# A change to a kernel

A Trainium2 kernel in Tile for eight cores. Each change is traced through the code before it is run; then its result is given, and at the end why.

## The inputs

From the reference program:

~~~python
kernel_name = 'mk_adaln_d1_jaxref_r4_b88a9c'
~~~

The reference program's inputs, by name, type and shape, before any split over the cores:

~~~text
L0_attn_x: bfloat16 [8, 512, 256]
L0_attn_in_proj_w: bfloat16 [1024, 256]
L0_attn_conv_w: bfloat16 [512, 4]
L0_attn_conv_b: bfloat16 [512]
L0_attn_x_proj_w: bfloat16 [48, 512]
L0_attn_dt_proj_w: bfloat16 [512, 16]
L0_attn_dt_proj_b: bfloat16 [512]
L0_attn_A_log: bfloat16 [512, 16]
L0_attn_D: bfloat16 [512]
L0_attn_out_proj_w: bfloat16 [256, 512]
L0_attn_ln1_w: bfloat16 [256]
L0_attn_ln1_b: bfloat16 [256]
L0_attn_ffn_w1: bfloat16 [512, 256]
L0_attn_ffn_b1: bfloat16 [512]
L0_attn_ffn_w2: bfloat16 [256, 512]
L0_attn_ffn_b2: bfloat16 [256]
L0_attn_ln2_w: bfloat16 [256]
L0_attn_ln2_b: bfloat16 [256]
L0_ffn_gate_w: bfloat16 [256, 8]
L0_ffn_gate_b: bfloat16 [8]
L0_ffn_w1: bfloat16 [8, 256, 1024]
L0_ffn_b1: bfloat16 [8, 1024]
L0_ffn_w2: bfloat16 [8, 1024, 256]
L0_ffn_b2: bfloat16 [8, 256]
L0_c: bfloat16 [8, 256]
L0_wmod: bfloat16 [256, 1536]
~~~

## The kernel

This version passes the check below. Parts that the changes do not touch are left out, as marked.

~~~python
from contextlib import ExitStack
import concourse.tile as tile
from concourse import bass, mybir
AF = mybir.ActivationFunctionType
ALU = mybir.AluOpType
F32 = mybir.dt.float32
BF = mybir.dt.bfloat16
I32 = mybir.dt.int32
U32 = mybir.dt.uint32
F16 = mybir.dt.float16
SW = 256
ET = mybir.EngineType
P = 128
L = 512
DM = 256
DI = 512
DS = 16
NE = 8
FF = 1024
CH = [(0, 256), (256, 256)]
STEP = 512
HC = 256
def input_shard_spec():
    ax = ("core_a", "core_b", "hbm")
    return {"L0_attn_x": (ax, None, None), "L0_c": (ax, None)}
def kernel(tc, ins, outs):
# ... lines 27 to 34 left out
    act, vec, pool, pe, sp = nc.scalar, nc.vector, nc.gpsimd, nc.tensor, nc.sync
    def rows(ap):
        return ap.rearrange("(r f) -> r f", f=P)
    with tc.sbuf_pool(name="const", bufs=1) as cp, \
         tc.tile_pool(name="dram", bufs=1, space=bass.MemoryType.DRAM) as dp, \
# ... lines 40 to 43 left out
        pp = prep.__enter__()
        prepsum = tc.psum_pool(name="prepsum", bufs=8)
        ppps = prepsum.__enter__()
        def pre(shape=(P, 512), dt=F32):
            return ppps.tile(list(shape), dt, name="pre", tag="pre")
        x_sb = [cp.tile([P, 2, DM], BF, name=f"x_sb{i}") for i in range(2)]
        cT = pp.tile([P, 2], BF, name="cT")
        wmA = pp.tile([P, 2, 512], BF, name="wmA")
        inw = pp.tile([P, 4, DM], BF, name="inw")
        inz = pp.tile([P, 4, DM], BF, name="inz")
        convw = pp.tile([P, 16], BF, name="convw")
        vecA = pp.tile([8, P], BF, name="vecA")
        vecB = pp.tile([12, P], BF, name="vecB")
        xpw = pp.tile([48, DI], BF, name="xpw")
        dtw = pp.tile([P, 4, DS], BF, name="dtw")
        alog = pp.tile([P, 4, DS], BF, name="alog")
        gatew = cp.tile([P, 2, NE], BF, name="gatew")
        gateb = cp.tile([P, NE], BF, name="gateb")
        fb2 = cp.tile([P, DM], BF, name="fb2")
        fb2r = cp.tile([1, DM], BF, name="fb2r")
        b1v = cp.tile([P, NE, P], BF, name="b1v")
        w1 = cp.tile([P, NE, 2, FF], BF, name="w1")
        w2 = cp.tile([P, NE, 8, DM], BF, name="w2")
        ident = cp.tile([P, P], BF, name="ident")
        e0 = cp.tile([P, P], BF, name="e0")
        ones = cp.tile([P, P], BF, name="ones")
        upper = cp.tile([P, P], BF, name="upper")
        iota = cp.tile([P, 512], F16, name="iota")
        iota8 = cp.tile([P, NE], F32, name="iota8")
        sel = cp.tile([P, NE + 2, SW], BF, name="sel")
        heT = cp.tile([P, 8, SW], BF, name="heT")
        hg = cp.tile([P, 2, SW], BF, name="hg")
        dA = [cp.tile([P, STEP], F32, name=f"dA{i}") for i in range(6)]
        nhalf = pp.tile([P, 2], F32, name="nhalf")
        st0 = pp.tile([P, 4, 6], F32, name="st0")
        mv0 = pp.tile([P, 4, 2], F32, name="mv0")
        rs0 = pp.tile([P, 2, 2], F32, name="rs0")
        xh = [pp.tile([P, 2, DM], BF, name=f"xh{i}") for i in range(2)]
        vTA = cp.tile([P, 8], F32, name="vTA")
        vTB = cp.tile([P, 12], F32, name="vTB")
        b30 = cp.tile([P, 4], F32, name="b30")
        c30 = cp.tile([P, 1], F32, name="c30")
        ci = cp.tile([1, 4], I32, name="ci")
        yTs = [cp.tile([P, 2, SW], BF, name=f"yTs{i}") for i in range(2)]
        eps = cp.tile([P, 2], F32, name="eps")
        b99 = cp.tile([P, 4], F32, name="b99")
        b1c = cp.tile([P, 4], BF, name="b1c")
        sc_bf = cp.tile([P, 2], BF, name="sc_bf")
        modA = pp.tile([P, 4], F32, name="modA")
        hT = [cp.tile([P, L], BF, name=f"hT{k}") for k in range(2)]
        dconv = pp.tile([P, 16, P], BF, name="dconv")
        WxT = pp.tile([P, 2, DI], BF, name="WxT")
        WzT = pp.tile([P, 2, DI], BF, name="WzT")
        xpT = pp.tile([P, 4, 48], BF, name="xpT")
        dtT = cp.tile([DS, DI], BF, name="dtT")
        xr = [pp.tile([P, L + 4], BF, name=f"xr{b}") for b in range(4)]
        xsT = [cp.tile([P, 4, HC], BF, name=f"xsT{c}") for c in range(2)]
        xdT = [cp.tile([48, HC], BF, name=f"xdT{c}") for c in range(2)]
        ygT = [cp.tile([P, L], BF, name=f"ygT{b}") for b in range(4)]
        cdram = dp.tile([DS, L], BF, name="cdram")
        CB = [cp.tile([P, DS, HC], BF, name=f"CB{c}", tag=f"CB{c}") for c in range(2)]
        Btok = [cp.tile([P, 2, DS], F32, name=f"Btok{c}") for c in range(2)]
        diagB = [[cp.tile([P, 8, P], BF, name=f"diagB{s}{h}") for h in range(2)] for s in range(4)]
        A = cp.tile([P, 4, DS], F32, name="A")
        dt = [[cp.tile([P, HC], F32, name=f"dt{c}{b}") for b in range(4)] for c in range(2)]
        uT = [[cp.tile([P, 2, P], BF, name=f"uT{c}{b}") for b in range(4)] for c in range(2)]
        diagD = cp.tile([P, 4, P], BF, name="diagD")
        outT = cp.tile([P, 4, DM], BF, name="outT")
        w1T = cp.tile([P, 2, DI], BF, name="w1T")
        w2T = cp.tile([P, 4, DM], BF, name="w2T")
        RT = cp.tile([P, 2, DM], BF, name="RT")
        G = cp.tile([P, DM], F32, name="G")
        gbr = cp.tile([P, DM], F32, name="gbr")
        cb1 = cp.tile([P, DM], F32, name="cb1")
        sbr = cp.tile([P, DM], F32, name="sbr")
        xB = cp.tile([P, 4, DM], F32, name="xB")
        hl = [cp.tile([P, DS], F32, name=f"hl{b}") for b in range(4)]
        outst = [cp.tile([P, 2, DM], BF, name=f"outst{i}") for i in range(2)]
        VB = {"D": 0, "ln1_w": 4, "ln1_b": 6, "ffn_b1": 8}
        def vcol(nm, i):
            if nm in VB:
                return vTB[:, VB[nm] + i:VB[nm] + i + 1]
            j = {"conv_b": 0, "dt_proj_b": 4}[nm] + i
            return vTA[:, j:j + 1]
        def cs(c):
            return slice(c * HC, (c + 1) * HC)
# ... lines 130 to 152 left out
        for tl in (gateb, fb2, b1v, e0, sel):
# ... lines 154 to 162 left out
        for tl in (heT, hg, *yTs):
            pool.memset(tl[:], 0.0)
        warm = pre()
        def warmup(n):
            for _ in range(n):
                pe.matmul(out=warm[:], lhsT=ident[:], rhs=ident[:].unsqueeze(1).to_broadcast([P, 4, P]),
                          start=True, stop=True)
        warmup(6)
        act.activation(out=sc_bf[:], in_=cT[:], func=AF.Silu)
        def trw(dst, src_, k, eng):
            pw = pre((P, DI), BF)
            for b in range(4):
                pe.transpose(out=pw[:, b * P:(b + 1) * P], in_=src_[:, b, k * P:(k + 1) * P], identity=ident[:])
            (eng.copy if eng is act else eng.tensor_copy)(out=dst[:, k, :], in_=pw[:])
        def mk_dconv(h):
            pool.affine_select(out=dconv[:, 8 * h:8 * h + 8, :],
                               in_=convw[:, 8 * h:8 * h + 8].unsqueeze(2).to_broadcast([P, 8, P]),
                               compare_op=ALU.is_equal, fill=0.0, base=0, pattern=[[0, 8], [-1, P]],
                               channel_multiplier=1)
        def ln0_stats(i):
            for s in range(2):
                vec.bn_stats(out=st0[:, 2 * i + s, :], in_=x_sb[i][:, s, :])
            for s in range(2):
                vec.bn_aggr(out=mv0[:, 2 * i + s, :], in_=st0[:, 2 * i + s, :])
            vec.tensor_scalar(out=rs0[:, i, :], in0=mv0[:, 2 * i:2 * i + 2, 1], scalar1=1e-5, scalar2=None, op0=ALU.add)
            pool.tensor_tensor(out=rs0[:, i, :], in0=rs0[:, i, :], in1=nhalf[:], op=ALU.pow)
        def ln0_norm(i):
            for s in range(2):
                vec.tensor_scalar(out=xh[i][:, s, :], in0=x_sb[i][:, s, :], scalar1=mv0[:, 2 * i + s, 0:1],
                                  scalar2=rs0[:, i, s:s + 1], op0=ALU.subtract, op1=ALU.mult)
        def mk_hT(c):
            pt = [pre((P, HC), BF) for _ in range(2)]
            for s in range(2):
                for k in range(2):
                    pe.transpose(out=pt[k][:, s * P:(s + 1) * P], in_=xh[c][:, s, k * P:(k + 1) * P], identity=ident[:])
            vec.tensor_scalar(out=hT[0][:, cs(c)], in0=pt[0][:], scalar1=modA[:, 0:1], scalar2=modA[:, 2:3],
                              op0=ALU.mult, op1=ALU.add)
            act.activation(out=hT[1][:, cs(c)], in_=pt[1][:], func=AF.Identity, scale=modA[:, 1:2], bias=modA[:, 3:4])
# ... lines 201 to 211 left out
        vec.tensor_scalar(out=modA[:, 0:2], in0=pm[:, 0:2], scalar1=1.0, scalar2=None, op0=ALU.add)
        vec.tensor_copy(out=modA[:, 2:4], in_=pm[:, 2:4])
        ln0_norm(0)
        def in_x(c):
            for b in range(4):
                px = pre((P, HC))
                for k in range(2):
                    pe.matmul(out=px[:], lhsT=WxT[:, k, b * P:(b + 1) * P], rhs=hT[k][:, cs(c)],
                              start=(k == 0), stop=(k == 1))
                if b % 2:
                    act.copy(out=xr[b][:, 3 + c * HC:3 + (c + 1) * HC], in_=px[:])
                else:
                    vec.tensor_copy(out=xr[b][:, 3 + c * HC:3 + (c + 1) * HC], in_=px[:])
        def conv(c):
            for b in range(4):
                px = pre((P, HC))
                for t in range(4):
                    pe.matmul(out=px[:], lhsT=dconv[:, 4 * b + t, :], rhs=xr[b][:, c * HC + t:(c + 1) * HC + t],
                              start=(t == 0), stop=(t == 3))
                act.activation(out=xsT[c][:, b, :], in_=px[:], func=AF.Silu, bias=vcol("conv_b", b))
# ... lines 232 to 246 left out
        def mk_diagB(s, h):
            pool.affine_select(out=diagB[s][h][:],
                               in_=Btok[s // 2][:, s % 2, 8 * h:8 * h + 8].unsqueeze(2).to_broadcast([P, 8, P]),
                               compare_op=ALU.is_equal, fill=0.0, base=0, pattern=[[0, 8], [-1, P]],
                               channel_multiplier=1)
# ... lines 252 to 266 left out
        vec.tensor_copy(out=vTA[:], in_=pvA[:])
        vec.tensor_scalar(out=b30[:], in0=vTA[:, 4:8], scalar1=-1.0, scalar2=30.0, op0=ALU.mult, op1=ALU.add)
# ... lines 269 to 273 left out
        vec.tensor_copy(out=xpT[:], in_=pxp[:])
# ... lines 275 to 279 left out
        vec.tensor_copy(out=dtT[:], in_=pdt[:])
# ... lines 281 to 286 left out
        for b in range(4):
# ... lines 288 to 292 left out
            if b == 0:
                m0 = pp.tile([P, HC], F32, name="m0")
# ... lines 295 to 299 left out
        vec.scalar_tensor_tensor(out=dt[0][0][:], in0=pd0[:], scalar=vcol("dt_proj_b", 0), in1=m0[:],
                                 op0=ALU.add, op1=ALU.max)
        u0 = pp.tile([P, HC], BF, name="u0")
        vec.tensor_tensor(out=u0[:], in0=dt[0][0][:], in1=xsT[0][:, 0, :], op=ALU.mult)
        vec.tensor_scalar(out=A[:], in0=A[:], scalar1=-1.0, scalar2=None, op0=ALU.mult)
# ... lines 305 to 307 left out
        vec.tensor_copy(out=uT[0][0][:], in_=pu0[:].rearrange("p (s d) -> p s d", s=2))
        def dt_path(alloc, wk, c, b, fast=False):
            pd = alloc((P, HC))
            pe.matmul(out=pd[:], lhsT=dtT[:, b * P:(b + 1) * P], rhs=xdT[c][0:DS, :], start=True, stop=True)
            m = wk.tile([P, HC], F32, name="spm", bufs=2)
# ... lines 313 to 320 left out
            u = wk.tile([P, HC], BF, name="u", bufs=1)
# ... lines 322 to 333 left out
        vec.tensor_copy(out=vTB[:], in_=pvB[:])
# ... lines 335 to 337 left out
        prep.__exit__(None, None, None)
        pbig = stack.enter_context(tc.psum_pool(name="big", bufs=3, reuse_waits="tile"))
        py = stack.enter_context(tc.psum_pool(name="py", bufs=1, reuse_waits="tile"))
        pps = stack.enter_context(tc.psum_pool(name="ps", bufs=4, reuse_waits="tile"))
        sc = stack.enter_context(tc.sbuf_pool(name="scan", bufs=4, reuse_waits="tile"))
        tail = [0]
        def ps(shape=(P, 512), dt=F32):
            if tail[0]:
                tail[0] += 1
                if tail[0] % 2:
                    return pbig.tile(list(shape), dt, name="big", tag="big")
            return pps.tile(list(shape), dt, name="ps", tag="ps")
        latep = tc.sbuf_pool(name="late", bufs=1, reuse_waits="tile")
        lp = latep.__enter__()
        outw = lp.tile([P, 2, DI], BF, name="outw")
        fw1 = lp.tile([P, 4, DM], BF, name="fw1")
        fw2 = lp.tile([P, 2, DI], BF, name="fw2")
        wmG = lp.tile([P, 2, 4, DM], BF, name="wmG")
        ln2bc = lp.tile([P, 2, DM], BF, name="ln2bc")
        gab = lp.tile([P, 2, DM], F32, name="gab")
        sg = lp.tile([P, 2, DM], F32, name="sg")
# ... lines 359 to 372 left out
        def late_prep():
            for src_, dst, nb, kb in ((outw, outT, 2, 4), (fw1, w1T, 4, 2), (fw2, w2T, 2, 4)):
                for k0 in range(0, kb, 2):
                    pw = ps((P, 2, nb * P), BF)
                    for k in range(2):
                        for b in range(nb):
                            pe.transpose(out=pw[:, k, b * P:(b + 1) * P], in_=src_[:, b, (k0 + k) * P:(k0 + k + 1) * P],
                                         identity=ident[:])
                    act.copy(out=dst[:, k0:k0 + 2, :], in_=pw[:])
                    yield
            pi = ps((P, P))
            pe.matmul(out=pi[:], lhsT=ones[:], rhs=upper[:], start=True, stop=True)
            for i in range(4):
                vec.tensor_scalar(out=iota[:, i * P:(i + 1) * P], in0=pi[:], scalar1=float(i * P), scalar2=None, op0=ALU.add)
            vec.tensor_scalar(out=iota8[:], in0=pi[:, 0:NE], scalar1=-1.0, scalar2=None, op0=ALU.add)
            vec.tensor_scalar(out=b99[:], in0=vTB[:, 8:12], scalar1=0.99, scalar2=None, op0=ALU.mult)
            vec.tensor_scalar(out=b1c[:], in0=vTB[:, 8:12], scalar1=0.01, scalar2=None, op0=ALU.mult)
            pr = ps((P, 2, DM))
            for k in range(2):
                for fb in range(4):
                    pe.matmul(out=pr[:, k, :], lhsT=fw1[:, fb, k * P:(k + 1) * P], rhs=w2T[:, fb, :],
                              start=(fb == 0), stop=(fb == 3))
            act.activation(out=RT[:], in_=pr[:], func=AF.Copy, scale=0.01)
            yield
            pr = ps((P, DM))
            for fb in range(4):
                pe.matmul(out=pr[:], lhsT=b1c[:, fb:fb + 1].to_broadcast([P, P]), rhs=w2T[:, fb, :],
                          start=(fb == 0), stop=(fb == 3))
            yield
            vec.tensor_tensor(out=fb2[0:1, :], in0=pr[0:1, :], in1=fb2r[:], op=ALU.add)
            pgs = []
            for i, j in enumerate(((0, 3), (1, 2))):
                pg = ps((P, 2, DM))
                for i2, jj in enumerate(j):
                    for k in range(2):
                        pe.matmul(out=pg[:, i2, :], lhsT=sc_bf[:, k:k + 1].to_broadcast([P, P]),
                                  rhs=wmG[:, k, jj, :], start=(k == 0), stop=(k == 1))
                pgs.append(pg)
            act.activation(out=gab[:], in_=pgs[0][:], func=AF.Abs)
            yield
            vec.tensor_scalar(out=sg[:], in0=pgs[0][:], scalar1=0.0, scalar2=2.0, op0=ALU.is_ge, op1=ALU.mult)
            act.copy(out=sbr[:], in_=pgs[1][:, 0, :])
            act.activation(out=cb1[:], in_=pgs[1][:, 1, :], func=AF.Identity, bias=1.0)
            yield
            vec.tensor_scalar(out=gab[:], in0=gab[:], scalar1=0.25, scalar2=None, op0=ALU.max)
            vec.scalar_tensor_tensor(out=gab[:], in0=sg[:], scalar=-1.0, in1=gab[:], op0=ALU.add, op1=ALU.mult)
            yield
            pool.tensor_copy(out=gbr[:], in_=gab[:, 1, :])
            pool.tensor_tensor(out=G[:], in0=gab[:, 0, :], in1=ln2bc[:, 0, :], op=ALU.mult)
            pool.tensor_tensor(out=gab[:, 0, :], in0=gab[:, 0, :], in1=ln2bc[:, 1, :], op=ALU.mult)
            for i in range(2):
                yield
                pool.tensor_tensor(out=xB[:, 2 * i:2 * i + 2, :], in0=x_sb[i][:],
                                   in1=gab[:, 0:1, :].to_broadcast([P, 2, DM]), op=ALU.add)
        steps = []
        for c, (t0, T) in enumerate(CH):
# ... lines 429 to 432 left out
        N = len(steps)
# ... lines 434 to 436 left out
        def dAv(i):
            T = CH[steps[i][0]][1]
            return dA[i % 6][:].rearrange("p (a t) -> p a t", t=T)
# ... lines 440 to 452 left out
        def dbx(i):
# ... lines 454 to 459 left out
            if i == n0 - 6:
                d0 = sc.tile([P, 4, DS], F32, name="d0", bufs=1)
# ... lines 462 to 466 left out
            if i >= n0 - 2 and (i + 2 - n0) % 8 == 0 and i + 2 < N:
                bb = (i + 2 - n0) // 8
                cg = sc.tile([P, DS], BF, name="cg", bufs=2)
                pool.tensor_tensor(out=cg[:], in0=cgs[1][:, bb, :], in1=hl[bb][:], op=ALU.mult)
                cgs[1, bb] = cg
            pb_ = pbig.tile([P, STEP], F32, name="big", tag="big")[:].rearrange("p (a t) -> p a t", t=T)
# ... lines 473 to 484 left out
        def scan(i):
            c, b, q = steps[i]
            T = CH[c][1]
            h = sc.tile([P, STEP], BF, name="h")[:].rearrange("p (a t) -> p a t", t=T)
            vec.tensor_tensor_scan(out=h.rearrange("p a t -> p (a t)"), data0=dA[i % 6][:],
                                   data1=pbs.pop(i).rearrange("p a t -> p (a t)"),
                                   initial=0.0, op0=ALU.mult, op1=ALU.add)
            hs[i] = h
        def hmul(i):
            if i < 0 or i >= N:
                return
            c, b, q = steps[i]
            t0, T = CH[c]
            ng = STEP // T
            h = hs.pop(i)
            if c + 1 < len(CH):
                act.copy(out=hl[b][:, ng * q:ng * q + ng], in_=h[:, :, T - 1])
            hc = sc.tile([P, STEP], BF, name="hc")[:].rearrange("p (a t) -> p a t", t=T)
            (vec if (c == 0 and i % 4 == 3) or i == N - 1 else pool).tensor_tensor(out=hc, in0=h, in1=CB[t0 // HC][:, ng * q:ng * q + ng, t0 % HC:t0 % HC + T], op=ALU.mult)
            hcs[i] = hc
        def ysum(i):
# ... lines 506 to 510 left out
            if q == 0:
                yps[b] = py.tile([P, HC], F32, name="yp")[:, 0:T]
# ... lines 513 to 518 left out
        def yg(i):
            c, b, q = steps[i]
            t0, T = CH[c]
            vec.tensor_tensor(out=ygT[b][:, t0:t0 + T], in0=yps[b], in1=ygT[b][:, t0:t0 + T], op=ALU.mult)
        def rstd(mv, k, sb):
            r_ = wp.tile([P, 2], F32, name="rstd")
            act.activation(out=r_[:, 0:sb], in_=mv[:, 0:sb, 1], func=AF.Ln, bias=eps[:, k:k + 1])
            act.activation(out=r_[:, 0:sb], in_=r_[:, 0:sb], func=AF.Exp, scale=-0.5)
            return r_
        def stats(src_, sb):
            st = wp.tile([P, 2, 6], F32, name="st")
            mv = wp.tile([P, 2, 2], F32, name="mv")
            for s2 in range(sb):
                vec.bn_stats(out=st[:, s2, :], in_=src_[:, s2, :])
            for s2 in range(sb):
                vec.bn_aggr(out=mv[:, s2, :], in_=st[:, s2, :])
            return mv
        units = {}
        def post(c):
# ... lines 538 to 552 left out
            xh1 = wp.tile([P, 2, DM], BF, name="xh1", tag="tmpB")
# ... lines 554 to 557 left out
            h1T = wp.tile([P, 2, HC], BF, name="h1T", tag="tmpB")
# ... lines 559 to 566 left out
            fT = wp.tile([P, 4, HC], BF, name="fT", tag="tmpA")
            for f2 in range(2):
# ... lines 569 to 574 left out
                for f in range(2):
                    fb = 2 * f2 + f
                    act.activation(out=fT[:, fb, 0:T], in_=pf[:, f, :], func=AF.Relu, scale=0.99, bias=b99[:, fb:fb + 1])
            yield
            pf2 = ps((P, sb, DM))
            for s2 in range(sb):
                sl = slice(s2 * P, (s2 + 1) * P)
# ... lines 582 to 589 left out
            x1 = wp.tile([P, 2, DM], F32, name="x1", bufs=2)
# ... lines 591 to 600 left out
            h3f = wp.tile([P, 2, DM], F32, name="h3f", tag="tmpA")
# ... lines 602 to 605 left out
            h3 = wp.tile([P, 2, DM], BF, name="h3", bufs=2)
            for s2 in range(sb):
                vec.scalar_tensor_tensor(out=h3[:, s2, :], in0=h3f[:, s2, :], scalar=r_[:, s2:s2 + 1], in1=sbr[:],
                                         op0=ALU.mult, op1=ALU.add)
            units[c] = [x1, h3, None]
            yield
        def moe(c):
            x1, h3, _ = units[c]
            h3T = wp.tile([P, 2, SW], BF, name="h3T")
            pt = ps((P, 2, SW), BF)
            for k in range(2):
                for s2 in range(2):
                    pe.transpose(out=pt[:, k, s2 * P:(s2 + 1) * P], in_=h3[:, s2, k * P:(k + 1) * P], identity=ident[:])
            act.copy(out=h3T[:], in_=pt[:])
            yield
            pl = ps((P, 2, NE))
            for s2 in range(2):
                pe.matmul(out=pl[:, s2, :], lhsT=e0[:], rhs=gateb[:], start=True, stop=False)
                for k in range(2):
                    pe.matmul(out=pl[:, s2, :], lhsT=h3T[:, k, s2 * P:(s2 + 1) * P], rhs=gatew[:, k, :],
                              start=False, stop=(k == 1))
            yield
            m8 = wp.tile([P, 2, 8], F32, name="m8")
            ix = wp.tile([P, 2, 8], U32, name="ix")
            oh = wp.tile([P, 2, 2, 2, NE], BF, name="oh")
            mx = wp.tile([P, 2, 2, NE], BF, name="mx")
# ... lines 632 to 649 left out
            cnt = wp.tile([1, 2, NE], I32, name="cnt")
            vec.tensor_scalar(out=cnt[:, 0, :], in0=pc[0:1, 4, :], scalar1=1.0, scalar2=None, op0=ALU.max)
            vec.tensor_copy(out=cnt[:, 1, :], in_=pc[0:1, 5, :])
            posm = wp.tile([P, 2, NE], F32, name="posm")
            vec.tensor_tensor(out=posm[:], in0=pc[:, 0:2, :], in1=mx[:, 0, :, :], op=ALU.mult)
            def mk_S(e):
                S = wp.tile([P, 2, SW], BF, name="S", bufs=2)
                for s2 in range(2):
                    vec.tensor_scalar(out=S[:, s2, :], in0=iota[:, 0:SW], scalar1=posm[:, s2, e:e + 1], scalar2=None,
                                      op0=ALU.is_equal)
                return S
            S = mk_S(0)
# ... lines 662 to 667 left out
            for e in (0, 4):
                pe.move_shape([pe.shape_register(e + i) for i in range(4)],
                              [((c1_, ne[e + i]), unit, unit, unit) for i in range(4)])
                pe.move_shape([pe.shape_register(8 + e + i) for i in range(4)],
                              [((c1_, ne[e + i]), (c256, c2_), unit, unit) for i in range(4)])
                act.move_shape([act.shape_register(e + i) for i in range(4)],
                               [((c1_, ne[e + i]), (c256, c2_), unit, unit) for i in range(4)])
            _, off = nc.values_load_multi_w_load_instructions(
                cnt[0:1, 1, :], engines=[ET.DVE], min_val=0, max_val=2 * SW,
                skip_runtime_bounds_check_because="offsets in the 512 assignments of 256 tokens")
            yT = wp.tile([P, 2, 3 * SW], BF, name="yT")
            S1 = wp.tile([P, 2, 2, 2 * SW], BF, name="S1")
            prod = wp.tile([P, 2, 2, NE], F32, name="prod")
            gk = wp.tile([P, 2, 2], F32, name="gk")
            ST = wp.tile([P, 4, SW], BF, name="ST")
            yt = wp.tile([P, 4, DM], BF, name="yt")
            fill[0] = 0
            for e in range(NE + 3):
                if 0 <= e - 3:
                    vec.tensor_copy(out=yT[:, :, bass.ds(off[e - 3], SW)], in_=yTs[(e - 3) % 2][:])
                if 0 <= e - 2 < NE:
                    e2 = e - 2
                    pr, pr2, ar = pe.shape_register(e2), pe.shape_register(8 + e2), act.shape_register(e2)
                    po = ps((P, 2, SW))
                    pe.matmul(out=po[:].shape_from_register(pr2), lhsT=b1v[:, e2, :],
# ... lines 693 to 698 left out
                if 0 <= e - 1 < NE:
                    e1 = e - 1
                    pr, pr2, ar = pe.shape_register(e1), pe.shape_register(8 + e1), act.shape_register(e1)
                    for f2 in range(4):
                        pf = ps((P, 2, SW))
                        pe.matmul(out=pf[:].shape_from_register(pr2), lhsT=b1v[:, e1, :],
                                  rhs=sel[:, 2 * f2:2 * f2 + 2, :].shape_from_register(pr2), start=True, stop=False)
                        for f in range(2):
                            fb = 2 * f2 + f
                            for k in range(2):
                                pe.matmul(out=pf[:, f, :].shape_from_register(pr), lhsT=w1[:, e1, k, fb * P:(fb + 1) * P],
                                          rhs=hg[:, k, :].shape_from_register(pr), start=False, stop=(f == 1 and k == 1))
                        act.activation(out=heT[:, 2 * f2:2 * f2 + 2, :].shape_from_register(ar),
                                       in_=pf[:].shape_from_register(ar), func=AF.Relu)
                if e < NE:
                    pr, ar = pe.shape_register(e), act.shape_register(e)
                    pg = ps((P, 2, SW))
                    for k in range(2):
                        for s2 in range(2):
# ... lines 718 to 720 left out
                    if e + 1 < NE:
                        S = mk_S(e + 1)
# ... lines 723 to 732 left out
                if e == 8:
                    pst = ps((P, 4, SW), BF)
                    for q in range(4):
                        for s2 in range(2):
                            pe.transpose(out=pst[:, q, s2 * P:(s2 + 1) * P], in_=S1[:, 0, s2, q * P:(q + 1) * P],
                                         identity=ident[:])
                    (vec.tensor_copy if tail[0] else act.copy)(out=ST[:], in_=pst[:])
                yield
            fill[0] = 1
            pk = ps((P, 4, DM), BF)
            for q in range(4):
                for dh in range(2):
                    pe.transpose(out=pk[:, q, dh * P:(dh + 1) * P], in_=yT[:, dh, q * P:(q + 1) * P], identity=ident[:])
            if tail[0]:
                vec.tensor_copy(out=yt[:, 0:2, :], in_=pk[:, 0:2, :])
            else:
                act.copy(out=yt[:, 0:2, :], in_=pk[:, 0:2, :])
            act.copy(out=yt[:, 2:4, :], in_=pk[:, 2:4, :])
            yield
            acc = ps((P, 2, DM))
            for s2 in range(2):
                for q in range(4):
                    pe.matmul(out=acc[:, s2, :], lhsT=ST[:, q, s2 * P:(s2 + 1) * P], rhs=yt[:, q, :],
                              start=(q == 0), stop=(q == 3))
            while not tail[0]:
                yield
            for s2 in range(2):
                fo = wp.tile([P, DM], F32, name="fo")
                vec.tensor_tensor(out=fo[:], in0=acc[:, s2, :], in1=gbr[:], op=ALU.mult)
                vec.tensor_tensor(out=outst[c][:, s2, :], in0=fo[:], in1=x1[:, s2, :], op=ALU.add)
            yield
        wp = None
        cregs = None
        def load_cregs():
            _, v = nc.values_load_multi_w_load_instructions(
                ci[0:1, :], engines=[ET.PE, ET.Activation], min_val=1, max_val=SW,
                skip_runtime_bounds_check_because="constants 1, 256 and 2 written by this kernel")
            return v
        def bg0():
            todo = [(0, b) for b in range(1, 4)] + [(1, b) for b in range(4)]
            live = []
            k = 0
            while todo or live:
                if todo and k % 3 == 0:
                    live.append(dt_path(ps, sc, *todo.pop(0)))
                live = [p for p in live if next(p, 0) is None]
                k += 1
                yield
        def bg1():
            for _ in range(12):
                yield
            for s in range(2, 4):
                for h in range(2):
                    mk_diagB(s, h)
                    yield
            yield from late_prep()
        def bg_post(c, after=None):
            yield from post(c)
        def bg_moe(c):
            while c not in units:
                yield
            yield from moe(c)
        def weave(lo, hi, *bgs):
            for i in range(lo, hi):
                dbx(i + 2)
                hmul(i - 1)
                last = ysum(i - 3)
                scan(i)
                if last:
                    yg(i - 3)
                for bg in bgs:
                    next(bg, None)
                exps(i + 4)
        def drain():
            hmul(N - 1)
            for i in (N - 3, N - 2):
                if ysum(i):
                    yg(i)
            if ysum(N - 1):
                yg(N - 1)
# ... lines 813 to 819 left out
        for _ in b1:
            pass
        latep.__exit__(None, None, None)
        wp = stack.enter_context(tc.sbuf_pool(name="work", bufs=1, reuse_waits="tile"))
        cregs = load_cregs()
        strm = [bg_post(0), bg_moe(0)]
        weave(n0 + 3, N, *strm)
        drain()
        tail[0] = 1
        strm = [bg_post(1), *strm, bg_moe(1)]
        live = True
        while live:
            live = False
            for s in strm:
                live = next(s, 0) != 0 or live
        order.__exit__(None, None, None)
        ev = [cp.tile([P, 8, 2 * DM], BF, name=f"ev{i}", tag=f"CB{i}") for i in range(2)]
# ... lines 837 to 839 left out
        with tc.collective(replica_groups=[list(range(8))], shared_outs=[ev[0][:], ev[1][:]], sems=3) as cc:
            for i, (dst, src_) in enumerate(parts):
                cc.remote_dma_broadcast_einops(dst, src_, remote_sem=cc.sems[i], repeat="R p f -> S p R f")
            for i, (dst, src_) in enumerate(parts):
                cc.wait_inc(cc.sems[i], 16, acquire=[dst])
                if i == 0:
                    for s in range(2):
# ... lines 847 to 851 left out
~~~

## The check

Each version is built for the chip and then run in the instruction-level simulator with its race detector on. The run must end, and the outputs must be finite and agree with the reference within bounds. A version can fail by a data race, a semaphore race, a deadlock, NaN or inf, wrong values, a read of memory that it has not written, or a refusal by the build. The simulator fills memory that was never written with NaN and refuses most reads of bytes that still belong to an earlier tile. Tile gives a tile its slot at its first write; tiles of one tag take their slots in the order in which the code first writes them, while other ready work may be reordered; a deadlock over slots is found when the kernel is built.

## Change 1, to the kernel above

~~~diff
--- before.py
+++ after.py
@@ -86,7 +86,9 @@
         ci = cp.tile([1, 4], I32, name="ci")
         yTs = [cp.tile([P, 2, SW], BF, name=f"yTs{i}") for i in range(2)]
         eps = cp.tile([P, 2], F32, name="eps")
-        b99 = cp.tile([P, 4], F32, name="b99")
+        gbT = cp.tile([P, 2], F32, name="gbT")
+        sgT = cp.tile([P, 2], F32, name="sgT")
+        b1T = cp.tile([P, NE, 8], F32, name="b1T")
         b1c = cp.tile([P, 4], BF, name="b1c")
         sc_bf = cp.tile([P, 2], BF, name="sc_bf")
         modA = pp.tile([P, 4], F32, name="modA")
@@ -341,6 +343,7 @@
         pps = stack.enter_context(tc.psum_pool(name="ps", bufs=4, reuse_waits="tile"))
         sc = stack.enter_context(tc.sbuf_pool(name="scan", bufs=4, reuse_waits="tile"))
         tail = [0]
+        fin = [0]
         def ps(shape=(P, 512), dt=F32):
             if tail[0]:
                 tail[0] += 1
@@ -378,21 +381,20 @@
                         for b in range(nb):
                             pe.transpose(out=pw[:, k, b * P:(b + 1) * P], in_=src_[:, b, (k0 + k) * P:(k0 + k + 1) * P],
                                          identity=ident[:])
-                    act.copy(out=dst[:, k0:k0 + 2, :], in_=pw[:])
+                    act.activation(out=dst[:, k0:k0 + 2, :], in_=pw[:], func=AF.Copy, scale=0.99 if dst is w2T else 1.0)
                     yield
             pi = ps((P, P))
             pe.matmul(out=pi[:], lhsT=ones[:], rhs=upper[:], start=True, stop=True)
             for i in range(4):
                 vec.tensor_scalar(out=iota[:, i * P:(i + 1) * P], in0=pi[:], scalar1=float(i * P), scalar2=None, op0=ALU.add)
             vec.tensor_scalar(out=iota8[:], in0=pi[:, 0:NE], scalar1=-1.0, scalar2=None, op0=ALU.add)
-            vec.tensor_scalar(out=b99[:], in0=vTB[:, 8:12], scalar1=0.99, scalar2=None, op0=ALU.mult)
-            vec.tensor_scalar(out=b1c[:], in0=vTB[:, 8:12], scalar1=0.01, scalar2=None, op0=ALU.mult)
+            vec.tensor_scalar(out=b1c[:], in0=vTB[:, 8:12], scalar1=0.01 / 0.99, scalar2=None, op0=ALU.mult)
             pr = ps((P, 2, DM))
             for k in range(2):
                 for fb in range(4):
                     pe.matmul(out=pr[:, k, :], lhsT=fw1[:, fb, k * P:(k + 1) * P], rhs=w2T[:, fb, :],
                               start=(fb == 0), stop=(fb == 3))
-            act.activation(out=RT[:], in_=pr[:], func=AF.Copy, scale=0.01)
+            act.activation(out=RT[:], in_=pr[:], func=AF.Copy, scale=0.01 / 0.99)
             yield
             pr = ps((P, DM))
             for fb in range(4):
@@ -409,6 +411,16 @@
                                   rhs=wmG[:, k, jj, :], start=(k == 0), stop=(k == 1))
                 pgs.append(pg)
             act.activation(out=gab[:], in_=pgs[0][:], func=AF.Abs)
+            yield
+            pgt = ps((P, 2))
+            for h in range(2):
+                for k in range(2):
+                    pe.matmul(out=pgt[:, h:h + 1], lhsT=wmG[:, k, 3, h * P:(h + 1) * P], rhs=sc_bf[:, k:k + 1],
+                              start=(k == 0), stop=(k == 1))
+            act.activation(out=gbT[:], in_=pgt[:], func=AF.Abs)
+            vec.tensor_scalar(out=sgT[:], in0=pgt[:], scalar1=0.0, scalar2=2.0, op0=ALU.is_ge, op1=ALU.mult)
+            vec.tensor_scalar(out=gbT[:], in0=gbT[:], scalar1=0.25, scalar2=None, op0=ALU.max)
+            vec.scalar_tensor_tensor(out=gbT[:], in0=sgT[:], scalar=-1.0, in1=gbT[:], op0=ALU.add, op1=ALU.mult)
             yield
             vec.tensor_scalar(out=sg[:], in0=pgs[0][:], scalar1=0.0, scalar2=2.0, op0=ALU.is_ge, op1=ALU.mult)
             act.copy(out=sbr[:], in_=pgs[1][:, 0, :])
@@ -574,7 +586,7 @@
                                   start=(k == 0), stop=(k == 1))
                 for f in range(2):
                     fb = 2 * f2 + f
-                    act.activation(out=fT[:, fb, 0:T], in_=pf[:, f, :], func=AF.Relu, scale=0.99, bias=b99[:, fb:fb + 1])
+                    act.activation(out=fT[:, fb, 0:T], in_=pf[:, f, :], func=AF.Relu, bias=vcol("ffn_b1", fb))
             yield
             pf2 = ps((P, sb, DM))
             for s2 in range(sb):
@@ -609,14 +621,111 @@
                                          op0=ALU.mult, op1=ALU.add)
             units[c] = [x1, h3, None]
             yield
+        def spin(n):
+            tl = ps()
+            for _ in range(n):
+                pe.matmul(out=tl[:], lhsT=ident[:], rhs=ident[:].unsqueeze(1).to_broadcast([P, 4, P]), start=True, stop=True)
+        def half_stats(src_, k):
+            st = wp.tile([P, 6], F32, name="sth", bufs=2)
+            mv = wp.tile([P, 2], F32, name="mvh", bufs=4)
+            r_ = wp.tile([P, 1], F32, name="rsh", bufs=4)
+            vec.bn_stats(out=st[:], in_=src_)
+            vec.bn_aggr(out=mv[:], in_=st[:])
+            pool.tensor_scalar(out=r_[:], in0=mv[:, 1:2], scalar1=(1e-12, 1e-5)[k], scalar2=-0.5, op0=ALU.add, op1=ALU.pow)
+            return mv, r_
+        def post_tail(c):
+            t0 = CH[c][0]
+            H = range(2)
+            pa = [ps((P, DM)) for _ in H]
+            for s2 in H:
+                ts = t0 + s2 * P
+                for k in range(2):
+                    pe.matmul(out=pa[s2][:, k * P:(k + 1) * P], lhsT=hT[k][:, ts:ts + P], rhs=ident[:],
+                              start=(k == 0), stop=False)
+                for b in range(4):
+                    pe.matmul(out=pa[s2][:], lhsT=ygT[b][:, ts:ts + P], rhs=outT[:, b, :], start=False, stop=(b == 3))
+            spin(4)
+            mr = [half_stats(pa[s2][:], 0) for s2 in H]
+            xh1 = wp.tile([P, 2, DM], BF, name="xh1", tag="tmpB")
+            h1T = wp.tile([P, 2, 2, P], BF, name="h1T", tag="tmpB")
+            for s2 in H:
+                vec.tensor_scalar(out=xh1[:, s2, :], in0=pa[s2][:], scalar1=mr[s2][0][:, 0:1], scalar2=mr[s2][1][:],
+                                  op0=ALU.subtract, op1=ALU.mult)
+            for s2 in H:
+                pt = ps((P, 2, P), BF)
+                for k in range(2):
+                    pe.transpose(out=pt[:, k, :], in_=xh1[:, s2, k * P:(k + 1) * P], identity=ident[:])
+                act.activation(out=h1T[:, s2, 0, :], in_=pt[:, 0, :], func=AF.Identity, scale=vcol("ln1_w", 0),
+                               bias=vcol("ln1_b", 0))
+                vec.tensor_scalar(out=h1T[:, s2, 1, :], in0=pt[:, 1, :], scalar1=vcol("ln1_w", 1), scalar2=vcol("ln1_b", 1),
+                                  op0=ALU.mult, op1=ALU.add)
+            yield
+            fT = wp.tile([P, 2, 4, P], BF, name="fT", tag="tmpA")
+            pf2 = []
+            for s2 in H:
+                pf = [ps((P, 2, P)) for _ in range(2)]
+                for fb in range(4):
+                    for k in range(2):
+                        pe.matmul(out=pf[fb // 2][:, fb % 2, :], lhsT=w1T[:, k, fb * P:(fb + 1) * P], rhs=h1T[:, s2, k, :],
+                                  start=(k == 0), stop=(k == 1))
+                for fb in range(4):
+                    if fb < 2:
+                        act.activation(out=fT[:, s2, fb, :], in_=pf[0][:, fb, :], func=AF.Relu, bias=vcol("ffn_b1", fb))
+                    else:
+                        vec.tensor_scalar(out=fT[:, s2, fb, :], in0=pf[1][:, fb - 2, :], scalar1=vcol("ffn_b1", fb),
+                                          scalar2=0.0, op0=ALU.add, op1=ALU.max)
+            for s2 in H:
+                p2 = ps((P, DM))
+                pf2.append(p2)
+                pe.matmul(out=p2[:], lhsT=e0[:], rhs=fb2[:], start=True, stop=False)
+                for k in range(2):
+                    pe.matmul(out=p2[:, k * P:(k + 1) * P], lhsT=h1T[:, s2, k, :], rhs=ident[:], start=False, stop=False)
+                    pe.matmul(out=p2[:], lhsT=h1T[:, s2, k, :], rhs=RT[:, k, :], start=False, stop=False)
+                for fb in range(4):
+                    pe.matmul(out=p2[:], lhsT=fT[:, s2, fb, :], rhs=w2T[:, fb, :], start=False, stop=(fb == 3))
+            spin(8)
+            fin[0] = 1
+            yield
+            x1 = wp.tile([P, 2, DM], F32, name="x1", bufs=2)
+            h3f = wp.tile([P, 2, DM], F32, name="h3f", tag="tmpA")
+            h3 = wp.tile([P, 2, DM], BF, name="h3", bufs=2)
+            def xa(s2):
+                vec.scalar_tensor_tensor(out=x1[:, s2, :], in0=pf2[s2][:], scalar=mr[s2][0][:, 0:1], in1=G[:],
+                                         op0=ALU.subtract, op1=ALU.mult)
+            def xb(s2):
+                vec.scalar_tensor_tensor(out=x1[:, s2, :], in0=x1[:, s2, :], scalar=mr[s2][1][:], in1=xB[:, t0 // P + s2, :],
+                                         op0=ALU.mult, op1=ALU.add)
+            def ha(s2):
+                vec.scalar_tensor_tensor(out=h3f[:, s2, :], in0=x1[:, s2, :], scalar=m3[s2][0][:, 0:1], in1=cb1[:],
+                                         op0=ALU.subtract, op1=ALU.mult)
+            def hb(s2):
+                vec.scalar_tensor_tensor(out=h3[:, s2, :], in0=h3f[:, s2, :], scalar=m3[s2][1][:], in1=sbr[:],
+                                         op0=ALU.mult, op1=ALU.add)
+            mr, m3 = [], []
+            mr.append(half_stats(pf2[0][:], 0))
+            xa(0)
+            xb(0)
+            m3.append(half_stats(x1[:, 0, :], 1))
+            ha(0)
+            mr.append(half_stats(pf2[1][:], 0))
+            hb(0)
+            xa(1)
+            xb(1)
+            m3.append(half_stats(x1[:, 1, :], 1))
+            ha(1)
+            hb(1)
+            units[c] = [x1, h3, None]
+            yield
         def moe(c):
             x1, h3, _ = units[c]
             h3T = wp.tile([P, 2, SW], BF, name="h3T")
-            pt = ps((P, 2, SW), BF)
-            for k in range(2):
-                for s2 in range(2):
-                    pe.transpose(out=pt[:, k, s2 * P:(s2 + 1) * P], in_=h3[:, s2, k * P:(k + 1) * P], identity=ident[:])
-            act.copy(out=h3T[:], in_=pt[:])
+            for s2 in range(2):
+                pt = ps((P, 2, P), BF)
+                for k in range(2):
+                    pe.transpose(out=pt[:, k, :], in_=h3[:, s2, k * P:(k + 1) * P], identity=ident[:])
+                act.copy(out=h3T[:, :, s2 * P:(s2 + 1) * P], in_=pt[:])
+                if c and not s2:
+                    spin(6)
             yield
             pl = ps((P, 2, NE))
             for s2 in range(2):
@@ -625,6 +734,8 @@
                     pe.matmul(out=pl[:, s2, :], lhsT=h3T[:, k, s2 * P:(s2 + 1) * P], rhs=gatew[:, k, :],
                               start=False, stop=(k == 1))
             yield
+            if c:
+                spin(3)
             m8 = wp.tile([P, 2, 8], F32, name="m8")
             ix = wp.tile([P, 2, 8], U32, name="ix")
             oh = wp.tile([P, 2, 2, 2, NE], BF, name="oh")
@@ -647,6 +758,8 @@
                 for i, (w_, v, s2) in enumerate(terms):
                     pe.matmul(out=pc[:, row, :], lhsT=w_[:], rhs=mx[:, v, s2, :], start=(i == 0), stop=(i == len(terms) - 1))
             yield
+            if c:
+                spin(3)
             cnt = wp.tile([1, 2, NE], I32, name="cnt")
             vec.tensor_scalar(out=cnt[:, 0, :], in0=pc[0:1, 4, :], scalar1=1.0, scalar2=None, op0=ALU.max)
             vec.tensor_copy(out=cnt[:, 1, :], in_=pc[0:1, 5, :])
@@ -672,6 +785,15 @@
                               [((c1_, ne[e + i]), (c256, c2_), unit, unit) for i in range(4)])
                 act.move_shape([act.shape_register(e + i) for i in range(4)],
                                [((c1_, ne[e + i]), (c256, c2_), unit, unit) for i in range(4)])
+            if c:
+                _, nv = nc.values_load_multi_w_load_instructions(
+                    cnt[0:1, 0, :], engines=[ET.DVE], min_val=1, max_val=SW,
+                    skip_runtime_bounds_check_because="counts of 256 tokens, clamped from below to 1")
+                for e in (0, 4):
+                    vec.move_shape([vec.shape_register(e + i) for i in range(4)],
+                                   [((1, nv[e + i]), (1, 1), (1, 1), (1, 1)) for i in range(4)])
+                    act.move_shape([act.shape_register(8 + e + i) for i in range(4)],
+                                   [((c1_, ne[e + i]), unit, unit, unit) for i in range(4)])
             _, off = nc.values_load_multi_w_load_instructions(
                 cnt[0:1, 1, :], engines=[ET.DVE], min_val=0, max_val=2 * SW,
                 skip_runtime_bounds_check_because="offsets in the 512 assignments of 256 tokens")
@@ -680,11 +802,15 @@
             prod = wp.tile([P, 2, 2, NE], F32, name="prod")
             gk = wp.tile([P, 2, 2], F32, name="gk")
             ST = wp.tile([P, 4, SW], BF, name="ST")
-            yt = wp.tile([P, 4, DM], BF, name="yt")
             fill[0] = 0
             for e in range(NE + 3):
                 if 0 <= e - 3:
-                    vec.tensor_copy(out=yT[:, :, bass.ds(off[e - 3], SW)], in_=yTs[(e - 3) % 2][:])
+                    if c:
+                        for dh in range(2):
+                            vec.tensor_scalar(out=yT[:, dh, bass.ds(off[e - 3], SW)], in0=yTs[(e - 3) % 2][:, dh, :],
+                                              scalar1=gbT[:, dh:dh + 1], scalar2=None, op0=ALU.mult)
+                    else:
+                        vec.tensor_copy(out=yT[:, :, bass.ds(off[e - 3], SW)], in_=yTs[(e - 3) % 2][:])
                 if 0 <= e - 2 < NE:
                     e2 = e - 2
                     pr, pr2, ar = pe.shape_register(e2), pe.shape_register(8 + e2), act.shape_register(e2)
@@ -701,15 +827,30 @@
                     pr, pr2, ar = pe.shape_register(e1), pe.shape_register(8 + e1), act.shape_register(e1)
                     for f2 in range(4):
                         pf = ps((P, 2, SW))
-                        pe.matmul(out=pf[:].shape_from_register(pr2), lhsT=b1v[:, e1, :],
-                                  rhs=sel[:, 2 * f2:2 * f2 + 2, :].shape_from_register(pr2), start=True, stop=False)
+                        if not c:
+                            pe.matmul(out=pf[:].shape_from_register(pr2), lhsT=b1v[:, e1, :],
+                                      rhs=sel[:, 2 * f2:2 * f2 + 2, :].shape_from_register(pr2), start=True, stop=False)
                         for f in range(2):
                             fb = 2 * f2 + f
                             for k in range(2):
                                 pe.matmul(out=pf[:, f, :].shape_from_register(pr), lhsT=w1[:, e1, k, fb * P:(fb + 1) * P],
-                                          rhs=hg[:, k, :].shape_from_register(pr), start=False, stop=(f == 1 and k == 1))
-                        act.activation(out=heT[:, 2 * f2:2 * f2 + 2, :].shape_from_register(ar),
-                                       in_=pf[:].shape_from_register(ar), func=AF.Relu)
+                                          rhs=hg[:, k, :].shape_from_register(pr), start=(c == 1 and k == 0),
+                                          stop=(k == 1 and (c == 1 or f == 1)))
+                        if not c:
+                            act.activation(out=heT[:, 2 * f2:2 * f2 + 2, :].shape_from_register(ar),
+                                           in_=pf[:].shape_from_register(ar), func=AF.Relu)
+                        for f in range(2) if c else ():
+                            fb = 2 * f2 + f
+                            if f2 % 2:
+                                vr = vec.shape_register(e1)
+                                vec.tensor_scalar(out=heT[:, fb, :].shape_from_register(vr),
+                                                  in0=pf[:, f, :].shape_from_register(vr), scalar1=b1T[:, e1, fb:fb + 1],
+                                                  scalar2=0.0, op0=ALU.add, op1=ALU.max)
+                            else:
+                                ar1 = act.shape_register(8 + e1)
+                                act.activation(out=heT[:, fb, :].shape_from_register(ar1),
+                                               in_=pf[:, f, :].shape_from_register(ar1), func=AF.Relu,
+                                               bias=b1T[:, e1, fb:fb + 1])
                 if e < NE:
                     pr, ar = pe.shape_register(e), act.shape_register(e)
                     pg = ps((P, 2, SW))
@@ -739,27 +880,29 @@
                     (vec.tensor_copy if tail[0] else act.copy)(out=ST[:], in_=pst[:])
                 yield
             fill[0] = 1
-            pk = ps((P, 4, DM), BF)
+            yt = [wp.tile([P, 2, DM], BF, name=f"yt{i}") for i in range(2)]
+            pk = [ps((P, 2, DM), BF) for _ in range(2)]
             for q in range(4):
                 for dh in range(2):
-                    pe.transpose(out=pk[:, q, dh * P:(dh + 1) * P], in_=yT[:, dh, q * P:(q + 1) * P], identity=ident[:])
-            if tail[0]:
-                vec.tensor_copy(out=yt[:, 0:2, :], in_=pk[:, 0:2, :])
-            else:
-                act.copy(out=yt[:, 0:2, :], in_=pk[:, 0:2, :])
-            act.copy(out=yt[:, 2:4, :], in_=pk[:, 2:4, :])
-            yield
-            acc = ps((P, 2, DM))
+                    pe.transpose(out=pk[q // 2][:, q % 2, dh * P:(dh + 1) * P], in_=yT[:, dh, q * P:(q + 1) * P],
+                                 identity=ident[:])
+            act.copy(out=yt[0][:], in_=pk[0][:])
+            (vec.tensor_copy if c else act.copy)(out=yt[1][:], in_=pk[1][:])
+            yield
+            acc = [ps((P, DM)) for _ in range(2)]
             for s2 in range(2):
                 for q in range(4):
-                    pe.matmul(out=acc[:, s2, :], lhsT=ST[:, q, s2 * P:(s2 + 1) * P], rhs=yt[:, q, :],
+                    pe.matmul(out=acc[s2][:], lhsT=ST[:, q, s2 * P:(s2 + 1) * P], rhs=yt[q // 2][:, q % 2, :],
                               start=(q == 0), stop=(q == 3))
-            while not tail[0]:
+            while not fin[0]:
                 yield
             for s2 in range(2):
-                fo = wp.tile([P, DM], F32, name="fo")
-                vec.tensor_tensor(out=fo[:], in0=acc[:, s2, :], in1=gbr[:], op=ALU.mult)
-                vec.tensor_tensor(out=outst[c][:, s2, :], in0=fo[:], in1=x1[:, s2, :], op=ALU.add)
+                if c:
+                    vec.tensor_tensor(out=outst[c][:, s2, :], in0=acc[s2][:], in1=x1[:, s2, :], op=ALU.add)
+                else:
+                    fo = wp.tile([P, DM], F32, name="fo")
+                    vec.tensor_tensor(out=fo[:], in0=acc[s2][:], in1=gbr[:], op=ALU.mult)
+                    vec.tensor_tensor(out=outst[c][:, s2, :], in0=fo[:], in1=x1[:, s2, :], op=ALU.add)
             yield
         wp = None
         cregs = None
@@ -786,6 +929,11 @@
                     mk_diagB(s, h)
                     yield
             yield from late_prep()
+            pb1 = ps((P, NE, 8), BF)
+            for e in range(NE):
+                pe.transpose(out=pb1[:, e, :], in_=b1v[0:NE, e, :], identity=ident[0:NE, 0:NE])
+            act.copy(out=b1T[:], in_=pb1[:])
+            yield
         def bg_post(c, after=None):
             yield from post(c)
         def bg_moe(c):
@@ -826,7 +974,7 @@
         weave(n0 + 3, N, *strm)
         drain()
         tail[0] = 1
-        strm = [bg_post(1), *strm, bg_moe(1)]
+        strm = [post_tail(1), *strm, bg_moe(1)]
         live = True
         while live:
             live = False
~~~

### Trace

1. Hunks in order.
 - Constants: `b99` goes; `gbT`, `sgT` (8 B each) and `b1T` (256 B) come.
 - `fin = [0]` comes.
 - `late_prep`: `w2T` scaled by 0.99, `b1c` and `RT` by 0.01/0.99; a new `pgt` bank and the chain to `gbT`, with one more yield.
 - `post`: Relu takes `vcol("ffn_b1", fb)`.
 - New `spin`, `half_stats`, `post_tail` (tags `tmpA`, `tmpB`, `sth`, `mvh`, `rsh`).
 - `moe`: `h3T` from two banks, spins, shape registers on vector and act 8..15, `gbT` on yT, biases from `b1T`, split `yt`, `pk`, `acc`, and a wait on `fin`.
 - `bg1`: `pb1` transposes into `b1T`.
 - `strm` starts with `post_tail(1)`.

2. Does the 0.99 rescaling keep the value? Before: relu(0.99(z+b))·W plus 0.01·(fw1·W) and 0.01·b·W. Now relu(z+b)·(0.99W); `RT` is fw1·(0.99W)·0.01/0.99, and the `b1c` product likewise carries 0.99/0.99. `dst is w2T` holds only for the fw2 triple, and both products come after that loop. The printed reader of `b99`, in `post`, changed too. `vTB` columns 8..11 are `ffn_b1`. The value is the same.

3. Is `gbT` the transposed `gbr`? `gbr` is `gab[:, 1, :]`, built from jj = 3. `pgt[:, h]` uses `wmG[:, k, 3, h*P:(h+1)*P]` as stationary and `sc_bf[:, k]` as moving: feature h·128+p on partition p. Abs, is_ge·2, max 0.25 and (sg−1)·|g| repeat the row version. The h=1 start clears the bank's bits, but column 0 is complete by then and its data stays, as the Trainium skill states on PSUM. Act and vector both read this bank, and the written dependency tracking serialises them.

4. Can `pgt` exhaust `ps` (4 banks)? Two `pgs` are live, so `pgt` is the third. `bg0` starts its last dt_path at k=18, while `bg1` idles 12 trips, spends 4 on diagB, 5 on weight transposes and 2 on the `pr` steps, reaching pgs near trip 24. dt_path is partly left out, as is the weaving of the two. One bank remains for it anyway, and the printed lines show no cycle.

5. `b1T`: the first `pf` matmul added `b1v[r,e,m]·sel[r,fb,:]`, where sel selects by row; its fill is left out. `pb1[:, e, :]` transposes rows 0..7 of `b1v`, giving [p, e, fb]. The bf16 output has rows of 8 elements, even and 16 B aligned, so the two-slot writes of a 2-byte transpose land in place. The copy into fp32 `b1T` runs in `bg1`; `for _ in b1: pass` sits before the work pool, though b1's binding is left out. `moe(1)` reads it later.

6. `post_tail` banks. tail goes 1→2: even takes `ps`, odd takes `big`. pa0=ps, pa1=big, spin=ps, pt0=big, pt1=ps. If moe(0) waits holding two acc banks, ps has two left: pa0 and the spin. pt1 then needs the spin's bank, which frees once PE has finished writing it, or pa0's, after `xh1`. Next come pf big, ps, big, ps, then p2_0=big, p2_1=ps, spin=big. Each pf frees at its Relu into `fT`; two acc plus p2_1 make three of four. No allocation waits on work that depends on it.

7. Does tag `tmpB` bite? The pool has bufs=1, and `h1T` is first written in trip s2=0 while the transposes of `xh1[:, 1]` come in trip 1. The h1T write must wait for xh1's release, hence for the trip-1 transposes. Do those wait on h1T? They need `xh1[:, 1]`, which vector wrote before either h1T write, and pt1 in `ps`, whereas pt0, pinned by the blocked readers, is in `big`. Nothing that reads h1T comes ahead of them on PE. So PE runs trip 1, xh1 frees, act and vector proceed. The alternation of pools closes this one.

8. `tmpA`: fT is read by the p2 matmuls, all traced before `h3f`; no cycle. `mvh` and `rsh`, four slots for six calls: the fifth takes the first's slot, last read while writing xh1. The closures use `mr` and `m3` after `mr, m3 = [], []`, each appended before its user.

9. Accumulation in pa: k=0 starts on columns 0..127 and clears the bank; k=1 without start lands on clear bits and overwrites; the ygT products add over all 256. p2 starts over its full width. Both agree with the skill's rule for first_mm.

10. moe(0) against moe(1): registers and bufs=1 tiles are shared. The second weave has n0+3=35 to 64, 29 trips. moe has about 16 yields up to the acc wait and post several (partly left out), so moe(0) should be waiting at tail. Round 1: fin is 0. Round 2: post_tail sets it, and moe(0) finishes. Round 3: units[1] exists and moe(1) begins. Its register loads come after moe(0)'s uses.

11. moe(1)'s expert loop. f=0: start, stop; f=1: start clears bits, f=0's data stays. Each f reads ne columns, exactly those written. Vector takes odd f2, act even, from separate banks; `heT` slices are disjoint and zeroed at first. `nv` and `ne` both come from cnt row 0. Vector's shape has literal 1s where act's has registers; whether the builder takes literals is not shown. Columns of `yTs` beyond the count are finite and later experts overwrite those inside 512. The final add drops `gbr`, matching the scaled yT.

12. `half_stats`: gpsimd works only on SBUF mv and r_, never on pa. Vector reads PSUM with one tensor input throughout. The constants 1e-12 and 1e-5 stand for `eps` columns whose fill is left out. Space grows by a few hundred bytes plus small tiles, and the total cannot be formed.

13. Weighing: no fault is established. The riskiest new access is h1T taking xh1's single slot mid-loop; `pt = ps((P, 2, P), BF)` alternating pools leaves the trip-1 transposes free to run. What remains open is the builder's view of vector `move_shape` literals and the pow on gpsimd. The forecast is that the version passes.

Verdict before the run: it passes the check (chance of passing: 75 in 100).

### Result

The version was refused by the build.

~~~text
AssertionError: tensor_scalar on nc.gpsimd: op0=add and op1=pow must each be one of bypass, add, subtract, mult, max, min, is_equal, is_gt, is_ge, is_le, is_lt, the Pool engine's TENSOR_SCALAR op set (neuron-cc: NCC_IXCG966 "Instruction engine check failed (Pool)"; a bit-vector op pair is a Vector-engine-only form there, NCC_IBIR766). not_equal and the bit-vector ops run on nc.vector.tensor_scalar; divide, pow, mod and abs_max on neither engine's tensor_scalar
~~~

## Trying a fix

The message refuses a `tensor_scalar` on `nc.gpsimd` whose ops are add and pow. The Pool engine's set for that instruction holds add but not pow, and the message says that neither engine's `tensor_scalar` takes pow. The only printed line with that pair is the one in the new `half_stats`, which forms (variance + 1e-12 or 1e-5) to the power -0.5. Step 13 left the pow on gpsimd open. A repair must supply the same reciprocal root in accepted forms. `ln0_stats` already raises to a power with `pool.tensor_tensor` and `nhalf`, in the version that passed. `nhalf` sits in `pp`, which is closed before `post_tail`, so it has to move to `cp`; its fill is left out and is likely -0.5. This keeps the root off the scalar engine.

~~~diff
--- before.py
+++ after.py
@@ -75,5 +75,5 @@
         hg = cp.tile([P, 2, SW], BF, name="hg")
         dA = [cp.tile([P, STEP], F32, name=f"dA{i}") for i in range(6)]
-        nhalf = pp.tile([P, 2], F32, name="nhalf")
+        nhalf = cp.tile([P, 2], F32, name="nhalf")
         st0 = pp.tile([P, 4, 6], F32, name="st0")
         mv0 = pp.tile([P, 4, 2], F32, name="mv0")
@@ -632,5 +632,6 @@
             vec.bn_stats(out=st[:], in_=src_)
             vec.bn_aggr(out=mv[:], in_=st[:])
-            pool.tensor_scalar(out=r_[:], in0=mv[:, 1:2], scalar1=(1e-12, 1e-5)[k], scalar2=-0.5, op0=ALU.add, op1=ALU.pow)
+            pool.tensor_scalar(out=r_[:], in0=mv[:, 1:2], scalar1=(1e-12, 1e-5)[k], scalar2=None, op0=ALU.add)
+            pool.tensor_tensor(out=r_[:], in0=r_[:], in1=nhalf[:, 0:1], op=ALU.pow)
             return mv, r_
         def post_tail(c):
~~~

The add alone is in the set that the message prints, and the power takes the form that `ln0_stats` already builds. `nhalf` now outlives the prep pool at a cost of 8 bytes of data per partition in `cp`. The values and the tile counts stay as they were. The main risk is a second fault behind the first: vector's `move_shape` with literal 1s, or a slot cycle in `post_tail`. The version more likely passes than not. Chance of passing: 64 in 100.

The patched version passed the check.

The run confirms that the build accepts the separate add and power, and that results agree in the simulator; the patched version was not run on a chip. The patch cures the fault for the check and adds no ordering beyond the dependency between its two instructions. It gives up the fused form: each of the six `half_stats` calls issues one more Pool instruction. The -0.5 in `nhalf` was guessed, since its fill is left out. The two hunks were not tested apart.

## Why change 1 failed

The rule that decides the case is a list of ops for each instruction form, and it comes from the build's message: support in `tensor_tensor` on one engine says nothing about `tensor_scalar` on the same engine. Before the change `ln0_stats` kept within it by adding 1e-5 on vector and raising to the power on gpsimd against a constant tile, while `rstd` used Ln and Exp on the scalar engine.

On a chip. The build refuses this version, so no program exists and nothing reaches a chip.

The trace in hindsight. Step 12 is where the fault was missed. For the engines in `half_stats` it checked that gpsimd touches only SBUF and that vector takes one PSUM input; it did not ask whether each op of `op0=ALU.add, op1=ALU.pow` is in gpsimd's set for `tensor_scalar`; add is and pow is not. Step 13 named "the pow on gpsimd" as open and forecast a pass all the same.

The printed code held a strong hint: in `ln0_stats` the power is taken against `nhalf`. A tile kept to hold an exponent suggests that the scalar form was not available; it does not prove it.

Step 13's other open point, the literal 1s in vector's `move_shape`, turned out harmless: the patched version keeps them and passes.

Several points rested on less than they seemed to. In step 4, dt_path is partly left out, so that one bank is enough for it was not shown. In step 10 the counts of yields rest partly on lines left out, and in step 11 the load of `ne` is not printed. The pass of the patched version showed no fault in any of these places.

To carry over. When a change writes or moves a `tensor_scalar`, with one op or two, check each op against that engine's list for that instruction form; `pow` in `pool.tensor_tensor` does not make it legal in `pool.tensor_scalar`.
